# A change to a kernel

A Trainium2 kernel in raw Bass for eight cores. Each change is traced through the code before it is run; then its result is given, and at the end why.

## The inputs

From the reference program:

~~~python
kernel_name = 'mk_vit_tower_d2_tok_img1024_r4_b74220'
~~~

The reference program's inputs, by name, type and shape, before any split over the cores:

~~~text
x: float32 [16, 3, 96, 96]
L0_tok_W1: float32 [768, 256]
L0_tok_b1: float32 [256]
L0_tok_W2: float32 [256, 256]
L0_tok_b2: float32 [256]
L0_attn_qkv_w: float32 [256, 768]
L0_attn_qkv_b: float32 [768]
L0_attn_out_w: float32 [256, 256]
L0_attn_out_b: float32 [256]
L0_attn_w1: float32 [256, 1024]
L0_attn_b1: float32 [1024]
L0_attn_w2: float32 [1024, 256]
L0_attn_b2: float32 [256]
L0_attn_g1: float32 [256]
L0_attn_be1: float32 [256]
L0_attn_g2: float32 [256]
L0_attn_be2: float32 [256]
L0_ffn_shared_up: float32 [2, 128, 256]
L0_ffn_shared_down: float32 [2, 256, 128]
L0_ffn_routed_up: float32 [16, 128, 256]
L0_ffn_routed_down: float32 [16, 256, 128]
L0_ffn_router_w: float32 [16, 256]
L1_attn_Wq: float32 [256, 256]
L1_attn_bq: float32 [256]
L1_attn_Wk: float32 [256, 256]
L1_attn_bk: float32 [256]
L1_attn_Wv: float32 [256, 256]
L1_attn_bv: float32 [256]
L1_attn_Wo: float32 [256, 256]
L1_attn_bo: float32 [256]
L1_ffn_in_proj_w: float32 [4, 768, 256]
L1_ffn_in_proj_b: float32 [4, 768]
L1_ffn_out_proj_w: float32 [4, 256, 256]
L1_ffn_out_proj_b: float32 [4, 256]
L1_ffn_ln1_w: float32 [4, 256]
L1_ffn_ln1_b: float32 [4, 256]
L1_ffn_lin1_w: float32 [4, 1024, 256]
L1_ffn_lin1_b: float32 [4, 1024]
L1_ffn_lin2_w: float32 [4, 256, 1024]
L1_ffn_lin2_b: float32 [4, 256]
L1_ffn_ln2_w: float32 [4, 256]
L1_ffn_ln2_b: float32 [4, 256]
L1_ffn_gate_w: float32 [4, 256]
L1_ffn_gate_b: float32 [4]
~~~

## The kernel

This version passes the check below. Parts that the changes do not touch are left out, as marked.

~~~python
from contextlib import ExitStack
import numpy as np
import concourse.bass as bass
from concourse import mybir
F32 = mybir.dt.float32
ALU = mybir.AluOpType
ACT = mybir.ActivationFunctionType
AX = mybir.AxisListType
P = 128
CORES = 8
IMAGES = 16
IMG = IMAGES // CORES
TOK = 36
T = IMG * TOK
D = 256
C = D // P
# ... lines 17 to 20 left out
FF = 1024
FB = FF // P
W1_PARTS = 3
KW = KP // W1_PARTS
BANK = 512
SHARED, ROUTED, TOPK = 2, 16, 4
MOE = SHARED + ROUTED
EXPERTS, TOP2 = 4, 2
# ... lines 29 to 32 left out
HC = P // HD
HB = HC // 2
STACKS = [3, 3, 3, 3, 2, 2]
STACK = max(STACKS)
# ... lines 37 to 74 left out
    last = f"e{EXPERTS - 1}_qkv"
# ... lines 76 to 86 left out
GROUP = 4
SPAN = 5
HALVES = 2
# ... lines 90 to 92 left out
K_BLOCK = K_IDENT + P
K_HALF = K_BLOCK + P + HC
K_STACK = K_HALF + HB
# ... lines 96 to 99 left out
K_SHAPE = K_GROUP + GROUP
# ... lines 101 to 114 left out
def mix_places():
    first = np.zeros((P, 2, HALVES, IMG, 2, SPAN), np.float32)
# ... lines 117 to 125 left out
def build_tower(nc, patches, weights, biases, rows, residuals, router, gate, be2, constants, out):
# ... lines 127 to 129 left out
    with ExitStack() as ctx:
        def sb(name, shape):
            return ctx.enter_context(nc.sbuf_tensor(name, shape, F32))
        def sem(name):
            return ctx.enter_context(nc.semaphore(name))
        a_bank = [ctx.enter_context(nc.psum_tensor(f"a_bank{i}", [P, BANK], F32)) for i in range(3)]
        s_bank = ctx.enter_context(nc.psum_tensor("s_bank", [P, 2, BANK], F32))
        a_bank += [s_bank[:, 0], s_bank[:, 1]]
        f_bank = [ctx.enter_context(nc.psum_tensor(f"f_bank{i}", [P, BANK], F32)) for i in range(3)]
        w = sb("w", [P, held])
        kc = sb("kc", [P, K_SHAPE])
        bias = sb("bias", [P, nbias])
# ... lines 142 to 156 left out
        xt = sb("xt", [P, C, T])
# ... lines 158 to 195 left out
        xt3 = part(P, C * IMG, STACK, TOK)
        kx = [part(P, C, HB, T) for _ in range(EXPERTS - 1)]
        v_stack = part(STACK * TOK, IMG, D)
        ex = part(PADDED, HEADS, TOK)
        pt = part(STACK * TOK, len(STACKS), PADDED)
# ... lines 201 to 216 left out
        def late_part(*shape, partitions=T):
            nonlocal late
            at, late = late, late + int(np.prod(shape))
            assert late <= late_end
            names = "abc"[:len(shape)]
            return w[0:partitions, at:late].rearrange(
                f"p ({' '.join(names)}) -> p {' '.join(names)}", **dict(zip(names[1:], shape[1:])))
        res_rows = early_part(5, EXPERTS, D)
        out_b, gain1, bias1, bias2, gain2 = (res_rows[:, i] for i in range(5))
# ... lines 226 to 232 stand in the diff
        v_copies = late_part(IMG, D, partitions=STACK * TOK)
        k_sb = late_part(HEADS, HD, partitions=P)
        v_sb = late_part(HD, HEADS, partitions=P)
        qt = sb("qt", [P, EXPERTS, C, PADDED])
# ... lines 237 to 242 left out
        w_dma = {name: sem(f"{name}_dma") for name in source}
        patch_dma, ident_dma, shape_dma, bias_dma, row_dma, gates_dma = (
            sem(n) for n in ("patch_dma", "ident_dma", "shape_dma", "bias_dma", "row_dma", "gates_dma"))
        zeros_set, row_zero = sem("zeros_set"), sem("row_zero")
        first_row_zero, first_row_set = sem("first_row_zero"), sem("first_row_set")
        norm_centred, norm_ready, norm_ready_act = sem("norm_centred"), sem("norm_ready"), sem("norm_ready_act")
        norm_t_full, norm_t_ready = sem("norm_t_full"), sem("norm_t_ready")
        sum_full = sem("sum_full")
        up_full, hid_ready = sem("up_full"), sem("hid_ready")
        var_ready, rstd_ready = sem("var_ready"), sem("rstd_ready")
        residual_ready = sem("residual_ready")
        half_set, dve_step = sem("half_set"), sem("dve_step")
        tok_full, tok_ready = sem("tok_full"), sem("tok_ready")
        ones_set = sem("ones_set")
        qk_full, v_full = sem("qk_full"), sem("v_full")
        elu_exp, elu_ready = sem("elu_exp"), sem("elu_ready")
        vx_ready, q_t_full, q_t_ready = sem("vx_ready"), sem("q_t_full"), sem("q_t_ready")
        kv_full, kv_ready, y_full, y_ready = sem("kv_full"), sem("kv_ready"), sem("y_full"), sem("y_ready")
        y_t_full, y_t_ready = sem("y_t_full"), sem("y_t_ready")
        router_full, router_in, router_exp = sem("router_full"), sem("router_in"), sem("router_exp")
        moe_up_full, moe_gelu = sem("moe_up_full"), sem("moe_gelu")
        shared_full, routed_full, routed_summed = sem("shared_full"), sem("routed_full"), sem("routed_summed")
        rest_step = sem("rest_step")
        rest_out, dve_products, pe_sums = sem("rest_out"), sem("dve_products"), sem("pe_sums")
        q_copied, first_copied, pool_products = sem("q_copied"), sem("first_copied"), sem("pool_products")
        rest_ready, heads_full, heads_in, heads_exp, heads_out = (
            sem(n) for n in ("rest_ready", "heads_full", "heads_in", "heads_exp", "heads_out"))
        mix_full, mix_ready = sem("mix_full"), sem("mix_ready")
        stacked, pads_zero, x_ob_ready = sem("stacked"), sem("pads_zero"), sem("x_ob_ready")
        attn_taken, residual_dma, bias1_ready, x1_gained = (
            sem(n) for n in ("attn_taken", "residual_dma", "bias1_ready", "x1_gained"))
        means_ready, logits_full, gate_in, gate_exp, gate_ready = (
            sem(n) for n in ("means_ready", "logits_full", "gate_in", "gate_exp", "gate_ready"))
        gate_t_full, gate_t_ready, base_full, base_ready = (
# ... lines 277 to 283 stand in the diff
        attn_full, z1_ready, z1_t_full, x1_ready, x1_b_ready = (
            sem(n) for n in ("attn_full", "z1_ready", "z1_t_full", "x1_ready", "x1_b_ready"))
        eup_full, relu_ready = sem("eup_full"), sem("relu_ready")
        gain2_gated, ffn_full, ffn_taken, ffn_centred, acc_ready, out_dma = (
            sem(n) for n in ("gain2_gated", "ffn_full", "ffn_taken", "ffn_centred", "acc_ready", "out_dma"))
        block = ctx.enter_context(nc.Block())
        def weight(name, k, n, cols):
            at = place[name].start + k * n
            return w[:, at + cols.start:at + cols.stop]
        def bc(name, c):
            at = bcol[name][0] + c
            return bias[:, at:at + 1]
        def ident(r, n):
            return kc[r.start:r.stop, K_IDENT + r.start:K_IDENT + r.start + n]
        def k_place(e):
# ... lines 299 to 304 stand in the diff
            return (f_bank[1] if e + 1 < EXPERTS else a_bank[2])[0:T, 0:D]
        ffn_bank = [f_bank[1], a_bank[0], f_bank[2], f_bank[0]]
        def routed_place(r):
            if r < ROUTED - 2:
                return [a_bank[0], a_bank[4], a_bank[1], a_bank[3]][r // 2 % 4][0:T, D * (r % 2):D * (r % 2 + 1)]
            return [a_bank[3], f_bank[0]][r - (ROUTED - 2)][0:T, 0:D]
        rows_of = [slice(ROW * i, ROW * i + TOK) for i in range(IMG)]
        toks_of = [slice(TOK * i, TOK * (i + 1)) for i in range(IMG)]
# ... lines 313 to 326 left out
        rstd_of_attn = [first_root + n for n in (0, 1, 3, 5)]
        rstd_of_ffn = [first_root + n for n in (2, 4, 6, 7)]
        @block.sync
# ... lines 330 to 335 stand in the diff
            sp.dma_start(kc[:, K_IDENT:K_BLOCK], constants[:, K_IDENT:K_BLOCK]).then_inc(ident_dma, 16)
            for _ in range(2):
                load(next(names))
            sp.dma_start(kc[:, K_BLOCK:], constants[:, K_BLOCK:]).then_inc(shape_dma, 16)
            for dst, src in ((rt, router), (gt, gate), (be2_rows, be2)):
                sp.dma_start(dst[:], src).then_inc(gates_dma, 16)
# ... lines 342 to 357 stand in the diff
        @block.gpsimd
        def _(pool):
            t = Tally(pool)
# ... lines 361 to 375 left out
            for i in range(IMG):
                for c in range(C):
                    nc.gpsimd.tensor_copy(vx[:, c, i, P:], kc[tokens, K_IMAGE + i:K_IMAGE + i + 1]
                                          .to_broadcast([T, HC])).then_inc(ones_set, 1)
# ... lines 380 to 384 left out
            nc.gpsimd.tensor_tensor(heads_prod[:, on_pool], q_sb[:, on_pool].unsqueeze(2).to_broadcast(cube),
                                    k_sb.unsqueeze(1).to_broadcast(cube), ALU.mult).then_inc(pool_products, 1)
            pool.wait_ge(first_copied, 2)
# ... lines 388 to 406 stand in the diff
                pool.wait_ge(x1_gained, e + 1)
                pool.wait_ge(bias1_ready, 1)
                nc.gpsimd.tensor_tensor(x1_b[e % 2], x1_b[e % 2], bias1[:, e], ALU.add).then_inc(x1_b_ready, 1)
            def gain2_gate(e):
# ... lines 411 to 421 stand in the diff
            gain2_gate(1)
            for e in range(EXPERTS - 2):
                root(1)
# ... lines 425 to 430 left out
        def _(pe):
            t = Tally(pe)
            def wait_weight(name):
                pe.wait_ge(w_dma[name], 16)
            def project(o, lhs, name, n, cols, kn=C, start=True, stop=True):
                for k in range(kn):
                    last = nc.tensor.matmul(o, lhs[:, k], weight(name, k, n, cols),
                                            start=start and k == 0, stop=stop and k == kn - 1)
                return last
# ... lines 440 to 458 left out
            stay_warm(f_bank[0], "load")
            tok_bank = [a_bank[1], a_bank[0]]
            pe.wait_ge(patch_dma, 16)
            for part in range(W1_PARTS):
# ... lines 463 to 469 left out
                if part < W1_PARTS - 1:
                    stay_warm(f_bank[0], f"part{part}")
# ... lines 472 to 475 left out
            for k in range(C):
                pe.wait_ge(tok_ready, k + 1)
                last = nc.tensor.matmul(total, xt[:, k], weight("tok_w2", k, D, slice(0, D)), start=False, stop=k == C - 1)
# ... lines 479 to 487 left out
            for j, full in ((1, qk_full), (2, v_full), (0, qk_full)):
                project(qkv_bank[j], xt, "l0_qkv", 3 * D, slice(D * j, D * (j + 1)), start=False).then_inc(full, 1)
# ... lines 490 to 516 left out
            project(total, xt, "l0_out", D, slice(0, D), start=False).then_inc(sum_full, 1)
# ... lines 518 to 607 left out
            project(k_first, x_first, "l1_qkv", 3 * D, slice(D, 2 * D), start=False).then_inc(heads_full, 1)
# ... lines 609 to 614 left out
            for k in range(C):
                for r, f in quarters:
                    nc.tensor.matmul(q_rest_bank[r], x_rest[:, k, r], weight("l1_qkv", k, 3 * D, f),
                                     start=False, stop=k == C - 1)
            project(k_rest, x_rest, "l1_qkv", 3 * D, slice(D, 2 * D), start=False).then_inc(heads_full, 1)
            project(v_first, x_first, "l1_qkv", 3 * D, slice(2 * D, 3 * D), start=False).then_inc(heads_full, 1)
# ... lines 621 to 631 left out
            project(v_rest, x_rest, "l1_qkv", 3 * D, slice(2 * D, 3 * D), start=False).then_inc(heads_full, 1)
# ... lines 633 to 640 left out
            at = weight("mix_at", 0, 0, slice(0, MIX_COLUMNS - HALVES * IMG * 2 * TOK)).rearrange(
                "p (o f i b m) -> p o f i b m", o=2, f=HALVES, i=IMG, b=2)
            at_rest = weight("mix_at", 0, 0, slice(MIX_COLUMNS - HALVES * IMG * 2 * TOK, MIX_COLUMNS)).rearrange(
                "p (f c) -> p f c", f=HALVES)
            columns = mixed.rearrange("p (i b m) -> p i b m", i=IMG, b=2)
            def mix(n):
                first = TOK * n // (2 * GROUP)
                for f in range(HALVES):
                    last = nc.tensor.matmul(columns[P // 2 * f:P // 2 * (f + 1), :, :, first:first + SPAN],
# ... lines 650 to 656 left out
            stay_warm(f_bank[1], "rest")
# ... lines 658 to 664 left out
            stay_warm(f_bank[1], "back")
            wait_weight("l1_out")
            pe.wait_ge(mix_ready, 1)
            project(total, xt, "l1_out", D, slice(0, D), start=False).then_inc(sum_full, 1)
            stay_warm(f_bank[0], "norm4")
            norm_transposed()
            t.more(norm_t_ready, C)
            def project_qk(e, first=0, stop=2 * C):
                wait_weight(f"e{e}_qkv")
                for j in range(first, stop):
                    is_q, c = divmod(j, C)
                    o = [k_place, q_place][is_q](e)[:, T * c:T * (c + 1)]
                    f = D * (1 - is_q) + P * c
                    for k in range(C):
                        last = nc.tensor.matmul(o, weight(f"e{e}_qkv", k, 3 * D, slice(f, f + P)), xt[:, k],
                                                start=k == 0, stop=k == C - 1)
                    if c == C - 1:
                        last.then_inc([ek_full, eq_full][is_q], 1)
            def project_first_v(i):
                pe.wait_ge(stacked, 1)
                for k in range(C):
                    last = nc.tensor.matmul(a_bank[2][0:STACK * TOK, D * i:D * (i + 1)],
                                            xt3[:, IMG * k + i].rearrange("p s t -> p (s t)"),
# ... lines 688 to 705 stand in the diff
                    for i in range(IMG):
                        for b in range(2):
                            r = slice(P // 2 * b, P // 2 * (b + 1))
                            last = nc.tensor.matmul(s_bank[ROW * i:ROW * (i + 1), b, HB * TOK * c:HB * TOK * (c + 1)],
                                                    qt[r, e, c, TOK * i:TOK * i + ROW], kx[e][r, c, :, toks_of[i]],
                                                    start=True, stop=True)
                            if c == C - 1 and i == IMG - 1:
# ... lines 713 to 719 stand in the diff
                    o = a_bank[g // 4][0:n * TOK, PADDED * (g % 4):PADDED * (g % 4 + 1)]
                    last = nc.tensor.transpose(o, ex[:, STACK_AT[g]:STACK_AT[g] + n].rearrange("p n k -> p (n k)"),
                                               ident(slice(0, PADDED), PADDED))
                    if g in (3, len(STACKS) - 1):
                        last.then_inc(p_t_full, 1)
            def probs_values(e):
                pe.wait_ge(ev_ready, e + 1)
                if e == 2:
                    pe.wait_ge(base_ready, 1)
                for g, n in enumerate(STACKS):
                    if g in (0, 4):
                        pe.wait_ge(p_t_ready, 2 * e + g // 4 + 1)
                    f = slice(HD * STACK_AT[g], HD * (STACK_AT[g] + n))
                    for i in range(IMG):
                        last = nc.tensor.matmul(a_bank[2][rows_of[i], f], pt[0:n * TOK, g, rows_of[i]],
                                                v_stack[0:n * TOK, i, f], start=True, stop=True)
                last.then_inc(o_full, 1)
            def transpose_out(e):
                pe.wait_ge(o_ready, IMG * (e + 1))
# ... lines 739 to 742 left out
            def project_out(e):
                wait_weight(f"e{e}_out")
                o = a_bank[0][0:T, 0:D]
                for k in range(C):
                    pe.wait_ge(o_t_ready, C * e + k + 1)
                    product = nc.tensor.matmul(o, ot[:, k], weight(f"e{e}_out", k, D, slice(0, D)),
# ... lines 749 to 754 left out
                transpose_tokens(a_bank[0], z).then_inc(z1_t_full, 1)
            def up(e, j):
                wait_weight(f"e{e}_up")
# ... lines 758 to 766 stand in the diff
                    product = nc.tensor.matmul(up_place(j), weight(f"e{e}_up", k, FF, slice(P * j, P * (j + 1))), x1[:, k],
                                               start=k == 0, stop=k == C - 1)
                product.then_inc(eup_full, 1)
            def down(e, j):
                wait_weight(f"e{e}_down")
                o, last = down_place(e), e == EXPERTS - 1
                if j == 0 and last:
                    pe.wait_ge(o_ready, IMG * EXPERTS)
                    pe.wait_ge(x1_b_ready, EXPERTS)
                    nc.tensor.matmul(o, ident(tokens, T), x1_b[e % 2], start=True, stop=False)
                elif j == 0 and e:
                    pe.wait_ge(ffn_taken, e)
                pe.wait_ge(relu_ready, FB * e + j + 1)
                product = nc.tensor.matmul(o, hid[:, j], weight(f"e{e}_down", j, D, slice(0, D)),
                                           start=j == 0 and not last, stop=j == FB - 1)
# ... lines 782 to 788 stand in the diff
                pe.wait_ge(gates_dma, 16 * 3)
# ... lines 790 to 796 stand in the diff
                last = nc.tensor.matmul(f_bank[0][0:T, 0:EXPERTS], xm_t[:, c].rearrange("p i t -> p (i t)"), gt[:, c],
# ... lines 798 to 829 stand in the diff
                up(e, 2)
                if n < EXPERTS:
                    transpose_out(n)
# ... lines 833 to 850 stand in the diff
                    transpose_probs(n + 1)
                up(e, 7)
                down(e, 5)
                if n < EXPERTS:
                    transpose_z1(n)
            for j in range(FB - 2, FB):
                down(EXPERTS - 1, j)
        @block.scalar
        def _(act_e):
            t = Tally(act_e)
            a = nc.scalar
            act_e.dma_start(xp[:], patches).then_inc(patch_dma, 16)
            nc.scalar.preload_act_table_set("silu_and_others")
            act_e.dma_start(bias[:], biases).then_inc(bias_dma, 16)
            act_e.wait_ge(row_zero, 1)
            act_e.dma_start(row[0:1], rows.unsqueeze(0)).then_inc(row_dma, 16)
            def features(o, c):
                return o[:, T * c:T * (c + 1)]
            def scale_chunk():
                t.more(norm_centred)
                act_e.wait_ge(rstd_ready, rstd_of_norm[t.n[norm_centred.name] - 1])
                a.activation(z[:, P:], centred[:, P:], ACT.Identity, scale=rstd[:, 0:1]).then_inc(norm_ready_act, 1)
            def norm_taken(g=None, b=None):
                scale_chunk()
                t.more(norm_t_full)
                if g:
                    a.activation(xt[:, 0], features(a_bank[1], 0), ACT.Identity, scale=bc(g, 0), bias=bc(b, 0)
                                 ).then_inc(norm_t_ready, 1)
                else:
                    a.activation(xt[:, 0], features(a_bank[1], 0), ACT.Copy).then_inc(norm_t_ready, 1)
                t.more(norm_t_full)
            act_e.wait_ge(bias_dma, 16)
            for c in range(C):
                act_e.wait_ge(tok_full, c + 1)
                a.activation(xt[:, c], [a_bank[1], a_bank[0]][c][:, 0:T], ACT.Silu, bias=bc("tok_b1", c)).then_inc(tok_ready, 1)
            norm_taken("g1", "be1")
            nc.scalar.preload_act_table_set("exp_and_others")
            for n, j in enumerate((1, 0)):
                f, bank = slice(D * j, D * (j + 1)), [a_bank[0], f_bank[1]][j][0:T, 0:D]
                act_e.wait_ge(qk_full, n + 1)
                a.activation(qk_e[:, f], bank, ACT.Exp).then_inc(elu_exp, 1)
                a.activation(qk_pos[:, f], bank, ACT.Relu).then_inc(elu_exp, 1)
            act_e.wait_ge(q_t_full, 1)
            a.activation(xt[:].rearrange("p c t -> p (c t)"), a_bank[1][:, 0:C * T], ACT.Copy).then_inc(q_t_ready, 1)
            act_e.wait_ge(y_t_full, 1)
            y_t = a_bank[1][:, 0:C * PADDED].rearrange("p (c r) -> p c r", c=C)
            for i in range(IMG):
                a.activation(xt[:, :, toks_of[i]], y_t[:, :, rows_of[i]], ACT.Copy).then_inc(y_t_ready, 1)
            norm_taken("g2", "be2")
            nc.scalar.preload_act_table_set("gelu_and_others")
            for j in range(FB):
                act_e.wait_ge(up_full, j + 1)
                a.activation(hid[:, j], ffn_bank[j % len(ffn_bank)][:, 0:T], ACT.Gelu, bias=bc("l0_b1", j)).then_inc(hid_ready, 1)
            nc.scalar.preload_act_table_set("exp_and_others")
            norm_taken()
            act_e.wait_ge(router_in, 1)
            a.activation(probs[:], a_bank[3][0:T, 0:ROUTED], ACT.Exp, bias=lim[:, 0:1]).then_inc(router_exp, 1)
            for g in range(MOE // 2):
                act_e.wait_ge(moe_up_full, g + 1)
                a.activation(act_t[:, 2 * g:2 * g + 2].rearrange("p e t -> p (e t)"), f_bank[g % 3][:, 0:2 * T], ACT.Gelu
# ... lines 911 to 913 left out
            for c in range(C):
                t.more(norm_t_full)
                if c == 0:
                    a.activation(x_first[:, c].rearrange("p (b t) -> p b t", b=2),
                                 a_bank[1][:, 0:FIRST].unsqueeze(1).to_broadcast([P, 2, FIRST]), ACT.Copy
                                 ).then_inc(norm_t_ready, 1)
                    a.activation(x_rest[:, c].rearrange("p (a t) -> p a t", a=HEADS),
                                 a_bank[1][:, FIRST:T].unsqueeze(1).to_broadcast([P, HEADS, REST]), ACT.Copy
                                 ).then_inc(rest_ready, 1)
            act_e.wait_ge(heads_full, 1)
            a.activation(k_sb.rearrange("p a d -> p (a d)"), f_bank[1][:, 0:D], ACT.Copy).then_inc(first_copied, 1)
            act_e.wait_ge(heads_full, 4)
            a.activation(v_sb, f_bank[2][:, 0:D].rearrange("p (a d) -> p d a", d=HD), ACT.Copy).then_inc(first_copied, 1)
            for n, own in enumerate((not_on_pe, on_pe)):
                act_e.wait_ge(heads_in, n + 1)
                a.activation(hs[:, own], hs[:, own], ACT.Exp, scale=HD ** -0.5).then_inc(heads_exp, 1)
            act_e.wait_ge(mix_full, 1)
            a.activation(xt[:], mixed.rearrange("p (m c) -> p c m", c=C), ACT.Copy).then_inc(mix_ready, 1)
            norm_taken()
            def queries(e):
                act_e.wait_ge(eq_full, e + 1)
                if e == 0:
                    act_e.wait_ge(pads_zero, 2)
# ... lines 937 to 947 stand in the diff
            def probs_t(e):
                act_e.wait_ge(p_t_full, 2 * e + 1)
                a.activation(pt[:, 0:4].rearrange("p g q -> p (g q)"), a_bank[0][0:STACK * TOK, 0:4 * PADDED], ACT.Copy
                             ).then_inc(p_t_ready, 1)
                act_e.wait_ge(p_t_full, 2 * e + 2)
                m = STACKS[-1] * TOK
                a.activation(pt[0:m, 4:].rearrange("p g q -> p (g q)"), a_bank[1][0:m, 0:2 * PADDED], ACT.Copy
                             ).then_inc(p_t_ready, 1)
            def outputs_t(e):
                act_e.wait_ge(o_t_full, e + 1)
                for c in range(C):
                    o_t = a_bank[1][:, PADDED * c:PADDED * c + ROW * IMG].rearrange("p (i r) -> p i r", r=ROW)[:, :, 0:TOK]
                    a.activation(ot[:, c].rearrange("p (i t) -> p i t", t=TOK), o_t, ACT.Identity,
                                 bias=bc(f"e{e}_bv", c)).then_inc(o_t_ready, 1)
            def affine1(e):
                act_e.wait_ge(z1_t_full, e + 1)
                for c in range(C):
# ... lines 965 to 1012 stand in the diff
                if n < EXPERTS:
                    affine1(n)
        @block.vector
        def _(dve):
# ... lines 1017 to 1027 left out
            def normalised(src, dst):
                t.more(rstd_ready)
                return v.tensor_scalar(dst, src, mv[:, 0, 0:1], rstd[:, 0:1], ALU.subtract, ALU.mult)
            def norm(src):
# ... lines 1032 to 1034 left out
                v.tensor_scalar(z[:, 0:P], centred[:, 0:P], rstd[:, 0:1], None, ALU.mult).then_inc(norm_ready, 1)
            def norm_taken(g=None, b=None):
                t.more(norm_t_full, C)
                if g:
                    v.tensor_scalar(xt[:, 1], a_bank[3][:, 0:T], bc(g, 1), bc(b, 1), ALU.mult, ALU.add
                                    ).then_inc(norm_t_ready, 1)
                else:
                    v.tensor_copy(xt[:, 1], a_bank[3][:, 0:T]).then_inc(norm_t_ready, 1)
            def select(values, least, first, count, ne, work):
                above, equal, nth = work[:, 0, 0:ne], work[:, 1, 0:ne], work[:, 2, 0:ne]
                step(v.tensor_scalar(above, values, least, None, ALU.is_gt))
                step(v.tensor_scalar(equal, values, least, None, ALU.is_equal))
                step(v.tensor_reduce(lim[:], above, AX.X, ALU.add))
                step(v.tensor_tensor_scan(nth, first, equal, 0.0, ALU.mult, ALU.add))
                step(v.tensor_scalar(nth, nth, lim[:, 0:1], None, ALU.add))
                step(v.scalar_tensor_tensor(nth, nth, float(count), equal, ALU.is_le, ALU.mult))
# ... lines 1051 to 1057 left out
            v.tensor_scalar(var_eps[:, 0:1], mv[:, 0, 1:2], 1 + LN_EPS, LN_EPS ** 2, ALU.mult, ALU.add
# ... lines 1059 to 1065 left out
            v.tensor_scalar(xa[:], total, mv[:, 0, 0:1], rstd[:, 1:2], ALU.subtract, ALU.mult).then_inc(residual_ready, 1)
# ... lines 1067 to 1073 left out
            for i in range(IMG):
                v.tensor_scalar(vx[:, :, i, 0:P], f_bank[2][0:T, 0:D].rearrange("p (c f) -> p c f", f=P),
                                kc[tokens, K_IMAGE + i:K_IMAGE + i + 1], None, ALU.mult).then_inc(vx_ready, 1)
# ... lines 1077 to 1087 left out
            v.tensor_tensor(y.rearrange("p (c s d) -> p c s d", c=C, d=HD),
                            o[:, :, 0:P].rearrange("p c (s d) -> p c s d", d=HD),
                            d2.unsqueeze(3).to_broadcast([PADDED, C, HC, HD]), ALU.mult).then_inc(y_ready, 1)
# ... lines 1091 to 1124 left out
            v.tensor_copy(x_first[:, 1].rearrange("p (b t) -> p b t", b=2),
                          a_bank[3][:, 0:FIRST].unsqueeze(1).to_broadcast([P, 2, FIRST])).then_inc(norm_t_ready, 1)
            v.tensor_copy(x_rest[:, 1].rearrange("p (a t) -> p a t", a=HEADS),
                          a_bank[3][:, FIRST:T].unsqueeze(1).to_broadcast([P, HEADS, REST])).then_inc(rest_ready, 1)
# ... lines 1129 to 1135 left out
            def masked(own, values):
                cube = [P, own.stop - own.start, GROUP, HD]
                v.tensor_tensor(omask[:, own], values.unsqueeze(2).to_broadcast(cube),
                                share[:, own].unsqueeze(3).to_broadcast(cube), ALU.mult).then_inc(heads_out, 1)
# ... lines 1140 to 1144 left out
            v.tensor_tensor(pe_prod, q_sb[:, on_pe].rearrange("p a d -> p d a").unsqueeze(3).to_broadcast(cube),
                            heads_of(f_bank[1][:, 0:D]).rearrange("p b d -> p d b").unsqueeze(2).to_broadcast(cube),
                            ALU.mult).then_inc(dve_products, 1)
            dve.wait_ge(heads_full, 3)
            rest_q = heads_prod[:, HALF, 0:HEADS // 4]
            v.tensor_tensor(rest_q, heads_of(f_bank[0][:, 0:D // 4]),
                            kc[:, K_ROLE:K_GROUP].unsqueeze(2).to_broadcast(quarter), ALU.mult).then_inc(rest_step, 1)
            dve.wait_ge(rest_step, 1)
            step(v.tensor_reduce(q_rest, rest_q.rearrange("p a d -> p d a"), AX.X, ALU.add))
            step(v.tensor_tensor(heads_prod[:, HALF], q_rest.unsqueeze(1).to_broadcast(square),
                                 heads_of(s_bank[:, 1, 0:D]), ALU.mult))
# ... lines 1156 to 1163 left out
            v.tensor_tensor(heads_prod[:, HALF], hs[:, HALF].unsqueeze(1).to_broadcast(square),
                            heads_of(f_bank[0][:, 0:D]).rearrange("p b d -> p d b"), ALU.mult)
# ... lines 1166 to 1168 left out
            v.tensor_tensor(pe_prod, hs[:, on_pe].rearrange("p a b -> p b a").unsqueeze(3).to_broadcast(cube),
                            heads_of(f_bank[2][:, 0:D]).unsqueeze(2).to_broadcast(cube), ALU.mult).then_inc(dve_products, 1)
            step(v.tensor_reduce(hlim, hs, AX.X, ALU.add))
            step(v.reciprocal(hlim, hlim))
            group = kc[:, K_GROUP:K_SHAPE]
            v.tensor_tensor(share, hlim[:, 0:HALF].unsqueeze(2).to_broadcast([P, HALF, GROUP]),
                            group.unsqueeze(1).to_broadcast([P, HALF, GROUP]), ALU.mult)
            step(v.tensor_reduce(heads_o[:, HALF], heads_prod[:, HALF], AX.X, ALU.add))
            v.scalar_tensor_tensor(omask_rest, heads_o[:, HALF].unsqueeze(1).to_broadcast([P, GROUP, HD]), hlim[:, HALF:],
                                   group.unsqueeze(2).to_broadcast([P, GROUP, HD]), ALU.mult, ALU.mult).then_inc(rest_out, 1)
# ... lines 1179 to 1189 left out
            tr = xt[:].rearrange("p c (i t) -> p (c i) t", t=TOK)
            v.tensor_copy(xt3[:], tr.unsqueeze(2).to_broadcast([P, C * IMG, STACK, TOK])).then_inc(stacked, 1)
            step(v.tensor_reduce(xm[:].rearrange("p c i -> p (c i)"), tr, AX.X, ALU.add))
            v.tensor_scalar(xm_t[:].rearrange("p c i t -> p (c i) t"),
                            xm[:].rearrange("p c i -> p (c i)").unsqueeze(2).to_broadcast([P, C * IMG, TOK]),
                            1.0 / TOK, None, ALU.mult).then_inc(means_ready, 1)
# ... lines 1196 to 1202 stand in the diff
                    dve.wait_ge(o_full, e)
                    copies = v_copies
                v.tensor_tensor(v_stack[:], copies,
# ... lines 1206 to 1212 stand in the diff
                                           ALU.add, ALU.mult).then_inc(k_ready, 1)
            def shift_scores(e):
                dve.wait_ge(scores_full, 2 * (e + 1))
                s4 = s_bank[0:PADDED, :, 0:C * HB * TOK].rearrange("p b (n k) -> p b n k", k=TOK)
                m3 = mx[:].rearrange("p (b n) -> p b n", b=2)
                step(v.tensor_reduce(m3, s4, AX.X, ALU.max))
                v.tensor_tensor(ex[:].rearrange("p (b n) k -> p b n k", b=2), s4,
                                m3.unsqueeze(3).to_broadcast([PADDED, 2, C * HB, TOK]), ALU.subtract
                                ).then_inc(scores_in, 1)
# ... lines 1222 to 1225 left out
            def normalise_out(e):
                dve.wait_ge(o_full, e + 1)
                for r in rows_of:
                    v.tensor_tensor(on[r].rearrange("p (n d) -> p n d", d=HD),
                                    a_bank[2][r, 0:D].rearrange("p (n d) -> p n d", d=HD),
                                    ex_sum[r].unsqueeze(2).to_broadcast([TOK, HEADS, HD]), ALU.mult).then_inc(o_ready, 1)
# ... lines 1232 to 1237 left out
            def attn_normalised(n):
# ... lines 1239 to 1241 left out
                v.tensor_scalar(z[:], attn_sum, mv[:, 0, 0:1], rstd[:, 0:1], ALU.subtract, ALU.mult).then_inc(z1_ready, 1)
# ... lines 1243 to 1250 left out
            def accumulate(e):
                ffn = ffn_sum if e + 1 < EXPERTS else down_place(e)
                dve.wait_ge(gain2_gated, e + 1)
                v.scalar_tensor_tensor(xe[:], ffn, mv[:, 1, 0:1], gain2[:, e], ALU.subtract, ALU.mult
# ... lines 1255 to 1261 left out
                v.scalar_tensor_tensor(acc[:], xe[:], rstd[:, 1:2], acc[:], ALU.mult, ALU.add).then_inc(acc_ready, 1)
            dve.wait_ge(pads_zero, 2)
            v.memset(lg[:], -3e38)
            keys(0)
            shift_scores(0)
            values(0)
            sums(0)
            dve.wait_ge(logits_full, 1)
# ... lines 1270 to 1281 stand in the diff
                    normalise_out(n)
                if e:
                    ffn_norm(e - 1)
                else:
                    keep = select(lg[:, 0:EXPERTS], top[:, TOP2 - 1:TOP2], kc[tokens, K_FIRST:K_FIRST + EXPERTS], TOP2,
# ... lines 1287 to 1290 left out
                    v.scalar_tensor_tensor(gw[:], gw[:], lim[:, 0:1], keep, ALU.mult, ALU.mult).then_inc(gate_ready, 1)
# ... lines 1292 to 1297 left out
                    attn_normalised(n)
                if e == 0:
                    dve.wait_ge(base_full, 1)
                    v.tensor_tensor(acc[:], a_bank[2][0:T, 0:D], h[:], ALU.add).then_inc(base_ready, 1)
# ... lines 1302 to 1307 stand in the diff
    k = w.shape[0] // P
    return w.reshape(k, P, -1).transpose(1, 0, 2).reshape(P, -1)
def head_columns(order):
    return np.concatenate([np.arange(HD * n, HD * (n + 1)) for n in order])
def kernel(**inputs):
# ... lines 1313 to 1331 left out
    for e in range(EXPERTS):
# ... lines 1333 to 1335 left out
        w[f"e{e}_qkv"] = np.concatenate([iw[:, 0:2 * D], iw[:, 2 * D:][:, order]], axis=1)
        w[f"e{e}_out"] = f["out_proj_w"].T[order]
        w[f"e{e}_up"], w[f"e{e}_down"] = f["lin1_w"].T, f["lin2_w"].T
        vectors |= {f"e{e}_bq": ib[0:D], f"e{e}_bk": ib[D:2 * D], f"e{e}_bv": ib[2 * D:][order],
# ... lines 1340 to 1346 left out
    shared = {
# ... lines 1348 to 1350 left out
        "residuals": np.tile(np.concatenate([a[f"L1_ffn_{n}"].reshape(-1) for n in (
# ... lines 1352 to 1366 left out
~~~

## The check

Each version is built for the chip and then run in the instruction-level simulator with its race detector on. The run must end, and the outputs must be finite and agree with the reference within bounds. A version can fail by a data race, a semaphore race, a deadlock, NaN or inf, wrong values, a read of memory that it has not written, or a refusal by the build. The simulator fills memory that was never written with NaN and refuses most reads of bytes that still belong to an earlier tile.

## Change 1, to the kernel above

~~~diff
--- before.py
+++ after.py
@@ -226,7 +226,6 @@
         x_ob = early_part(EXPERTS, D)
         x1_b = [late_part(D) for _ in range(2)]
         kx.append(late_part(C, HB, T, partitions=P))
-        kt = late_part(EXPERTS, C, T, partitions=P)
         attn_sum = late_part(D)
         ffn_sum = late_part(D)
         v_tok = late_part(D)
@@ -277,7 +276,8 @@
             sem(n) for n in ("gate_t_full", "gate_t_ready", "base_full", "base_ready"))
         ek_full, eq_full, ev_full, ev_ready = (sem(n) for n in ("ek_full", "eq_full", "ev_full", "ev_ready"))
         ev_copied, ev_dma = sem("ev_copied"), sem("ev_dma")
-        k_copied, q_ready, k_ready = sem("k_copied"), sem("q_ready"), sem("k_ready")
+        q_ready, k_ready = sem("q_ready"), sem("k_ready")
+        first_v_full = sem("first_v_full")
         scores_full, scores_in, exp_ready, p_t_full, p_t_ready = (
             sem(n) for n in ("scores_full", "scores_in", "exp_ready", "p_t_full", "p_t_ready"))
         o_full, o_ready, o_t_full, o_t_ready = (sem(n) for n in ("o_full", "o_ready", "o_t_full", "o_t_ready"))
@@ -299,6 +299,8 @@
             return [a_bank[3], f_bank[1], f_bank[2], a_bank[4]][e][:, 0:C * T]
         def q_place(e):
             return a_bank[1][:, 0:C * T] if e == 0 else [f_bank[1], f_bank[2], a_bank[4]][e - 1][:, C * T:2 * C * T]
+        def v_place(e):
+            return [a_bank[0], f_bank[0], a_bank[2]][e - 1][0:T, 0:D]
         def up_place(j):
             return [f_bank[0], f_bank[2]][j % 2][:, 0:T]
         def down_place(e):
@@ -330,6 +332,13 @@
         def _(sp):
             def load(name):
                 sp.dma_start(w[:, place[name]], weights[:, source[name]]).then_inc(w_dma[name], 16)
+            def replicate_v(e):
+                sp.wait_ge(ev_copied, e)
+                if e > 1:
+                    sp.wait_ge(ev_ready, e)
+                for i in range(IMG):
+                    for s in range(STACK):
+                        sp.dma_start(v_copies[TOK * s:TOK * (s + 1), i], v_tok[toks_of[i]]).then_inc(ev_dma, 16)
             names = iter(source)
             for k in range(W1_PARTS):
                 load(next(names))
@@ -342,16 +351,17 @@
             for name in names:
                 if name == "e1_qkv":
                     sp.wait_ge(sum_full, 3)
-                    sp.dma_start(res_rows.rearrange("p a b c -> p (a b c)"), residuals).then_inc(residual_dma, 16)
-                if name == f"e{EXPERTS - 1}_qkv":
+                    for i in (0, 2, 3, 1, 4):
+                        n = EXPERTS * D
+                        sp.dma_start(res_rows[:, i].rearrange("p b c -> p (b c)"), residuals[:, n * i:n * (i + 1)]
+                                     ).then_inc(residual_dma, 16)
+                if name == f"e{EXPERTS - 1}_out":
                     sp.wait_ge(sum_full, 4)
+                if name == f"e{EXPERTS - 1}_up":
+                    replicate_v(1)
                 load(name)
-            for e in range(1, EXPERTS):
-                sp.wait_ge(ev_copied, e)
-                sp.wait_ge(ev_ready, e)
-                for i in range(IMG):
-                    for s in range(STACK):
-                        sp.dma_start(v_copies[TOK * s:TOK * (s + 1), i], v_tok[toks_of[i]]).then_inc(ev_dma, 16)
+            for e in range(2, EXPERTS):
+                replicate_v(e)
             sp.wait_ge(acc_ready, EXPERTS)
             sp.dma_start(out, acc[:]).then_inc(out_dma, 16)
             sp.wait_ge(out_dma, 16)
@@ -388,19 +398,13 @@
             pool.wait_ge(heads_exp, 1)
             nc.gpsimd.tensor_tensor(heads_prod[:, on_pool], hs[:, on_pool].unsqueeze(2).to_broadcast(cube),
                                     v_sb.unsqueeze(1).to_broadcast(cube), ALU.mult).then_inc(pool_products, 1)
-            pool.wait_ge(residual_dma, 16)
+            pool.wait_ge(residual_dma, 16 * 5)
             nc.gpsimd.tensor_tensor(bias1, bias1, bias2, ALU.add).then_inc(bias1_ready, 1)
             root()
             pool.wait_ge(norm_ready, 5)
             pool.wait_ge(norm_ready_act, 5)
             for e in range(EXPERTS):
                 nc.gpsimd.tensor_tensor(x_ob[:, e], z[:], out_b[:, e], ALU.add).then_inc(x_ob_ready, 1)
-            def keys(e):
-                pool.wait_ge(k_copied, e)
-                for c in range(C):
-                    nc.gpsimd.tensor_tensor(kx[e][:, c], kt[:, e, c].unsqueeze(1).to_broadcast([P, HB, T]),
-                                            kc[:, K_HALF:K_STACK].unsqueeze(2).to_broadcast([P, HB, T]), ALU.mult
-                                            ).then_inc(k_ready, 1)
             def residual1(e):
                 pool.wait_ge(z1_ready, e + 1)
                 nc.gpsimd.tensor_tensor(x1_b[e % 2], z[:], gain1[:, e], ALU.mult).then_inc(x1_gained, 1)
@@ -411,11 +415,8 @@
                 pool.wait_ge(gate_ready, 1)
                 nc.gpsimd.tensor_tensor(gain2[:, e], gain2[:, e], gw[:, e:e + 1].to_broadcast([T, D]), ALU.mult
                                         ).then_inc(gain2_gated, 1)
-            keys(1)
             root()
-            keys(2)
             residual1(0)
-            keys(3)
             gain2_gate(0)
             root()
             residual1(1)
@@ -688,18 +689,19 @@
                                             weight("e0_qkv", k, 3 * D, slice(2 * D, 3 * D)),
                                             start=k == 0, stop=k == C - 1)
                 if i == IMG - 1:
-                    last.then_inc(ev_full, 1)
+                    last.then_inc(first_v_full, 1)
             def project_v(e):
-                pe.wait_ge(o_ready, IMG * e)
-                project(a_bank[2][0:T, 0:D], xt, f"e{e}_qkv", 3 * D, slice(2 * D, 3 * D)).then_inc(ev_full, 1)
+                if e == 2:
+                    pe.wait_ge(gate_in, 1)
+                if e == 3:
+                    pe.wait_ge(o_ready, IMG * 2)
+                wait_weight(f"e{e}_qkv")
+                project(v_place(e), xt, f"e{e}_qkv", 3 * D, slice(2 * D, 3 * D)).then_inc(ev_full, 1)
             def scores(e):
                 if e == 0:
                     pe.wait_ge(pads_zero, 2)
                 else:
                     pe.wait_ge(scores_in, e)
-                if e == 2:
-                    pe.wait_ge(k_copied, 3)
-                    pe.wait_ge(q_ready, C * EXPERTS)
                 pe.wait_ge(k_ready, C * (e + 1))
                 for c in range(C):
                     pe.wait_ge(q_ready, C * e + c + 1)
@@ -713,7 +715,9 @@
                                 last.then_inc(scores_full, 1)
             def transpose_probs(e):
                 pe.wait_ge(exp_ready, e + 1)
-                if e:
+                if e == 0:
+                    pe.wait_ge(ev_copied, 1)
+                else:
                     pe.wait_ge(attn_taken, e)
                     pe.wait_ge(o_t_ready, C * e)
                 for g, n in enumerate(STACKS):
@@ -758,9 +762,9 @@
                 if FB * e + j >= 2:
                     pe.wait_ge(relu_ready, FB * e + j - 1)
                 elif j == 0:
-                    pe.wait_ge(gate_in, 1)
+                    pe.wait_ge(ev_copied, 2)
                 else:
-                    pe.wait_ge(k_copied, 2)
+                    pe.wait_ge(k_ready, C * 3)
                     pe.wait_ge(q_ready, C * 3)
                 for k in range(C):
                     pe.wait_ge(x1_ready, C * e + k + 1)
@@ -782,7 +786,7 @@
                 if j == FB - 1:
                     product.then_inc(ffn_full, 1)
             def gates_transposed():
-                pe.wait_ge(ev_copied, 2)
+                pe.wait_ge(ev_copied, 3)
                 pe.wait_ge(gate_ready, 1)
                 nc.tensor.transpose(a_bank[2][0:EXPERTS, 0:T], gw[:], ident(tokens, T)).then_inc(gate_t_full, 1)
             def gated_bias():
@@ -790,7 +794,7 @@
                 pe.wait_ge(gate_t_ready, 1)
                 nc.tensor.matmul(a_bank[2][0:T, 0:D], gw_t[:], be2_rows[:], start=True, stop=True).then_inc(base_full, 1)
             project_qk(0)
-            project_first_v(0)
+            project_v(1)
             add_bias(f_bank[0][0:T, 0:EXPERTS], "gate_b")
             pe.wait_ge(means_ready, 1)
             for c in range(C):
@@ -798,32 +802,34 @@
                                         start=False, stop=c == C - 1)
             last.then_inc(logits_full, 1)
             scores(0)
-            project_qk(1)
+            project_first_v(0)
             project_first_v(1)
+            project_qk(1, 0, 2)
             transpose_probs(0)
+            project_qk(1, 2, 4)
+            probs_values(0)
             project_qk(2, 0, 1)
-            probs_values(0)
             scores(1)
-            project_qk(2, 1, 2)
             transpose_out(0)
-            project_v(1)
+            project_qk(2, 1, 3)
             project_out(0)
-            project_qk(2, 2, 4)
-            pe.wait_ge(scores_in, 2)
-            project_qk(3, 0, 1)
+            project_qk(2, 3, 4)
             transpose_probs(1)
-            project_qk(3, 1, 3)
+            project_v(2)
             transpose_z1(0)
-            project_qk(3, 3, 4)
             for e in range(EXPERTS):
                 n = e + 1
                 if n < EXPERTS:
                     probs_values(n)
+                else:
+                    down(e - 1, FB - 2)
                 up(e, 0)
-                if e:
+                if 0 < e < EXPERTS - 1:
                     down(e - 1, FB - 2)
+                if n == EXPERTS:
+                    down(e - 1, FB - 1)
                 up(e, 1)
-                if e:
+                if 0 < e < EXPERTS - 1:
                     down(e - 1, FB - 1)
                 if n + 1 < EXPERTS:
                     scores(n + 1)
@@ -833,18 +839,21 @@
                 down(e, 0)
                 up(e, 3)
                 down(e, 1)
-                if n + 1 < EXPERTS:
-                    project_v(n + 1)
+                if e == 0:
+                    project_v(3)
                 if n < EXPERTS:
                     project_out(n)
                 up(e, 4)
                 down(e, 2)
                 if e == 0:
                     gates_transposed()
+                    pe.wait_ge(scores_in, 3)
+                    project_qk(3, 0, 2)
                 up(e, 5)
                 down(e, 3)
                 if e == 0:
                     gated_bias()
+                    project_qk(3, 2, 4)
                 up(e, 6)
                 down(e, 4)
                 if n + 1 < EXPERTS:
@@ -937,11 +946,6 @@
                 for c in range(C):
                     a.activation(qt[:, e, c, 0:T], features(q_place(e), c), ACT.Identity, bias=bc(f"e{e}_bq", c)
                                  ).then_inc(q_ready, 1)
-            def keys(e):
-                act_e.wait_ge(eq_full, e + 1)
-                for c in range(C):
-                    k = a.activation(kt[:, e, c], features(k_place(e), c), ACT.Identity, bias=bc(f"e{e}_bk", c))
-                k.then_inc(k_copied, 1)
             def exponentials(e):
                 act_e.wait_ge(scores_in, e + 1)
                 a.activation(ex[:], ex[:], ACT.Exp, scale=HD ** -0.5).then_inc(exp_ready, 1)
@@ -965,48 +969,46 @@
                     a.activation(x1[:, c], features(a_bank[0], c), ACT.Identity, scale=bc(f"e{e}_g1", c),
                                  bias=bc(f"e{e}_be1", c)).then_inc(x1_ready, 1)
             def copy_v(e):
-                act_e.wait_ge(ev_full, e + 1)
+                act_e.wait_ge(ev_full, e)
                 if e > 1:
                     act_e.wait_ge(ev_dma, 16 * IMG * STACK * (e - 1))
-                a.activation(v_tok, a_bank[2][0:T, 0:D], ACT.Copy).then_inc(ev_copied, 1)
+                a.activation(v_tok, v_place(e), ACT.Copy).then_inc(ev_copied, 1)
             def relu(e, j):
                 act_e.wait_ge(eup_full, FB * e + j + 1)
                 a.activation(hid[:, j], up_place(j), ACT.Relu, bias=bc(f"e{e}_b1", j)).then_inc(relu_ready, 1)
             queries(0)
+            copy_v(1)
             exponentials(0)
-            keys(1)
             probs_t(0)
             queries(1)
             act_e.wait_ge(gate_in, 1)
             a.activation(gw[:], gw[:], ACT.Exp).then_inc(gate_exp, 1)
             outputs_t(0)
-            copy_v(1)
             exponentials(1)
-            keys(2)
+            queries(2)
             probs_t(1)
-            queries(2)
+            copy_v(2)
             affine1(0)
             for e in range(EXPERTS):
                 n = e + 1
                 relu(e, 0)
-                if e == 0:
-                    keys(3)
                 relu(e, 1)
-                if e == 0:
-                    queries(3)
                 relu(e, 2)
                 if n < EXPERTS:
                     outputs_t(n)
                 relu(e, 3)
                 if n + 1 < EXPERTS:
                     exponentials(n + 1)
-                    copy_v(n + 1)
+                if e == 0:
+                    copy_v(3)
                 relu(e, 4)
                 if e == 0:
                     act_e.wait_ge(gate_t_full, 1)
                     a.activation(gw_t[:], a_bank[2][0:EXPERTS, 0:T], ACT.Copy).then_inc(gate_t_ready, 1)
                 relu(e, 5)
                 relu(e, 6)
+                if e == 0:
+                    queries(3)
                 if n + 1 < EXPERTS:
                     probs_t(n + 1)
                 relu(e, 7)
@@ -1196,7 +1198,7 @@
             def values(e):
                 m = STACK * TOK
                 if e == 0:
-                    dve.wait_ge(ev_full, 1)
+                    dve.wait_ge(first_v_full, 1)
                     copies = a_bank[2][0:m, :].rearrange("p (i f) -> p i f", i=IMG)
                 else:
                     dve.wait_ge(ev_dma, 16 * IMG * STACK * e)
@@ -1206,7 +1208,10 @@
                                 kc[0:m, K_STACK:K_IMAGE].unsqueeze(1).to_broadcast([m, IMG, D]), ALU.mult
                                 ).then_inc(ev_ready, 1)
             def keys(e):
-                dve.wait_ge(ek_full, e + 1)
+                if e:
+                    dve.wait_ge(eq_full, e + 1)
+                else:
+                    dve.wait_ge(ek_full, 1)
                 for c in range(C):
                     v.scalar_tensor_tensor(kx[e][:, c], k_place(e)[:, T * c:T * (c + 1)].unsqueeze(1).to_broadcast([P, HB, T]),
                                            bc(f"e{e}_bk", c), kc[:, K_HALF:K_STACK].unsqueeze(2).to_broadcast([P, HB, T]),
@@ -1270,12 +1275,14 @@
             step(v.tensor_copy(lg[:, 0:EXPERTS], f_bank[0][0:T, 0:EXPERTS]))
             step(v.max(top[:], lg[:]))
             v.tensor_scalar(gw[:], lg[:, 0:EXPERTS], top[:, 0:1], None, ALU.subtract).then_inc(gate_in, 1)
+            keys(1)
             normalise_out(0)
             shift_scores(1)
+            values(1)
             attn_norm(0)
             attn_normalised(0)
+            keys(2)
             sums(1)
-            values(1)
             for e in range(EXPERTS):
                 n = e + 1
                 if n < EXPERTS:
@@ -1302,6 +1309,8 @@
                 if n + 1 < EXPERTS:
                     values(n + 1)
                     sums(n + 1)
+                if e == 0:
+                    keys(3)
             ffn_norm(EXPERTS - 1)
             accumulate(EXPERTS - 1)
 def chunks(w):
~~~

### Trace

1. The diff, hunk by hunk.
   - `kt` leaves the late region, so later late parts move down by `EXPERTS*C*T` = 4·2·72 = 576 columns.
   - `k_copied` goes and `first_v_full` arrives.
   - `v_place(e)` puts v1 in `a_bank[0]`, v2 in `f_bank[0]` and v3 in `a_bank[2]`.
   - SP gets `replicate_v`, five residual DMAs, and the `sum_full` 4 wait moved from `e3_qkv` to `e3_out`.
   - Pool loses `keys` and waits for `residual_dma` 80.
   - PE: `project_v`, `scores`, `transpose_probs`, `up`, `gates_transposed` change waits. The projections are reordered, and `project_qk(3)` moves into trip 0.
   - ACT loses `keys`; `copy_v` and `queries` move.
   - DVE does `keys(1..3)`, reading PSUM directly.

2. Residuals. Five DMAs each add 16. Pool waits for `16 * 5` = 80, the full sum, so no partial count can pass. Each slice `residuals[:, n*i:n*(i+1)]` with n = 4·256 = 1024 matches `res_rows[:, i]`. `out_b`, `bias1`, `bias2` and `gain1` are read on Pool after that wait. `gain2` reaches DVE through `gain2_gated`.

3. SP order. Can `replicate_v(1)`, placed before the `e3_up` load, block a weight that its own wait needs? It needs `ev_copied` 1, so `copy_v(1)`, so `ev_full` 1, so the `e1_qkv` weight. That weight starts after `sum_full` 3, well before. ACT has only `queries(0)` in front. No cycle. `e3_qkv` may now land before `sum_full` 4. Which bytes it overlays is set in lines 37 to 114, left out; this remains unknown.

4. v staging. `copy_v(2)` waits for `ev_dma` 16·2·3·1 = 96, all six copies of v1. `replicate_v(2)` waits for `ev_copied` 2 and `ev_ready` 2, that is `values(0)` and `values(1)`, so `v_copies` has been read. `copy_v(3)` waits for 192, and `values(3)` for 288. The counts are exact totals.

5. v banks.
   - v1 in `a_bank[0]`: `transpose_probs(0)` waits for `ev_copied` 1 before it overwrites the bank.
   - v2 in `f_bank[0]`: the logits are read by `step(v.tensor_copy(lg...))` before `gate_in`, which `project_v(2)` awaits. `up(0,0)` then waits for `ev_copied` 2.
   - v3 in `a_bank[2]`: `o_ready` 4 means `normalise_out(1)` is done. `gates_transposed` waits for `ev_copied` 3.
   Each overwrite has its wait.

6. Deadlock, start. PE `transpose_probs(0)` needs `exp_ready` 1; ACT reaches it after `copy_v(1)`, whose producer precedes `scores(0)`. DVE `keys(1)` needs `eq_full` 2 from `project_qk(1, 2, 4)`, before `probs_values(0)`. `transpose_probs(1)` needs `attn_taken` 1, behind DVE `values(1)`, whose copies depend only on v1. `queries(2)` needs `eq_full` 3, issued before `transpose_probs(1)`. These chains advance.

7. Deadlock, trip 0. PE waits for `scores_in` 3 before `project_qk(3, 0, 2)`. DVE's `shift_scores(2)` stands in omitted lines. The printed tail after the `base_full` wait holds only the add into `acc`, `values`, `sums` and `keys(3)`, so it must precede that wait. `project_qk(3, 2, 4)` precedes `up(0,6)`, so ACT's `queries(3)` after `relu(0,6)` and DVE's `keys(3)` find `eq_full` 4. No cycle shows. The last trip runs `down(2,6)`, `up(3,0)`, `down(2,7)`, `up(3,1)`. These need relu counts 23, 23, 24 and 24, all from relus before `affine1(3)`.

8. The removed guard in `scores(2)`: `pe.wait_ge(k_copied, 3)` and `q_ready, C * EXPERTS`. k3 and q3 lie in `a_bank[4]`, which is `s_bank[:, 1]`. They are now written after `scores_in` 3, so scores(2) is consumed. Does `scores(3)` overwrite them too early? For c = 0 it awaits only `q_ready` 7, while ACT may read chunk 1, columns 216:288 of the same bank. But PE issues `up(1,1)` first, which needs `relu_ready` 8, and relu(0,7) follows `queries(3)` on ACT. `up(1,0)` also needs x1 from `affine1(1)`, later still on ACT. ScalarE's queue is strict FIFO. k3 is closed by `k_ready` 8.

9. `up(0,1)` writes `f_bank[2]`, where k2 and q2 lie. It waits for `k_ready` 6 and `q_ready` 6, both full. `down(0,0)` writes `f_bank[1]`; `scores(1)` already waited for `k_ready` 4 and all of `q_ready` 4. These overwrites are safe.

10. The engine change for keys. The old ACT `keys(e)` and ACT `queries(e)` were in one queue. Now DVE runs `kx[e][:, c]` from `k_place(e)`, and ACT runs `qt[:, e, c, 0:T]` from `q_place(e)`. For e = 1 both are in `f_bank[1]`: k at columns 0:144, q at 144:288, all 128 partitions. Is there an order?
    - DVE waits for `eq_full` 2 (`if e: dve.wait_ge(eq_full, e + 1)`).
    - ACT waits for `eq_full` 2 in `queries`, and printed lines show no `k_ready` wait there.
    - DVE shows no `q_ready` wait.
    Both are released by one increment. ACT's `probs_t(0)` in front is fed by transposes issued before `project_qk(1, 2, 4)`, so it does not reliably separate them.

11. The same holds for e = 2 in `f_bank[2]` (`keys(2)` after `attn_normalised(0)`, `queries(2)` after `exponentials(1)`) and for e = 3 in `a_bank[4]`. Expert 0 is free of it: k0 is in `a_bank[3]` and q0 in `a_bank[1]`. The Trainium skill's PSUM page states that two engines on one bank and quadrant collide even when both read and their columns are disjoint, and that an ordering between them is needed. The columns differ, so a byte-only check would see two reads and no conflict. Whether the simulator's detector counts read against read is not shown.

12. Operand legality of DVE `keys`: one PSUM tensor input, one SBUF tensor, a [P,1] scalar and an fp32 SBUF output. The code already uses this form for e = 0. `kx[3]` is written by DVE before `scores(3)` reads it under `k_ready` 8.

13. Weighing. The semaphore counts and waits close on the printed lines, and no cycle is found. The remaining fault is the unordered ACT and DVE access to one PSUM bank for experts 1 to 3, met first at `keys(1)` against `queries(1)` on `f_bank[1]`. The early `e3_qkv` load adds an unseen risk of the same kind. The forecast is a bank conflict, held with moderate confidence because both accesses are reads.

Verdict before the run: it fails with a data race (chance of passing: 45 in 100).

### Result

The version failed with a data race.

~~~text
PsumBankConflict: PSUM bank conflict (core 0): DVE READ(f_bank1) and the earlier Activation READ(f_bank1) both use PSUM bank 6, partitions 0-31, and nothing orders them: the earlier instruction is Activation instruction #54 and engine DVE is only synchronized with Activation instructions through #50.
Prior Instruction I-1336 : ACT Activation out=[dt.float32@qt_set+300:[[800, 128], [1, 72]]] in=[dt.float32@f_bank1_set+216:[[512, 128], [1, 72]], dt.float32@bias_set+37:[[90, 128], [1, 1]], 1, 0] func=ActivationFunctionType.Identity  update:S[q_ready]++1
Current Instruction I-1697 : DVE TensorScalarPtr wait:S[eq_full]>=2 out=[dt.float32@scratch_set+1008:[[4096, 128], [1, 288]]] in=[dt.float32@f_bank1_set:[[512, 128], [0, 4], [1, 72]], dt.float32@bias_set+38:[[90, 128], [1, 1]], dt.float32@kc_set+264:[[550, 128], [1, 4], [0, 72]]] op0=AluOpType.add reverse0=False op1=AluOpType.mult reverse1=False apply_transpose=False is_tensor_scalar_addr=False is_scalar_tensor_tensor=True is_tensor_tensor_scan=False negate_second_output=False  update:S[k_ready]++1
~~~

## Trying a fix

Step 10 found this fault. `keys(1)` on DVE, held only by `eq_full` 2, reads `f_bank[1]`, while ACT #54, chunk 1 of `queries(1)`, reads column 216; DVE knows ACT only through #50. Step 11's `f_bank[2]` and `a_bank[4]` need the same `q_ready` wait.

~~~diff
--- before.py
+++ after.py
@@ -1211,4 +1211,5 @@
                 if e:
                     dve.wait_ge(eq_full, e + 1)
+                    dve.wait_ge(q_ready, C * (e + 1))
                 else:
                     dve.wait_ge(ek_full, 1)
~~~

The counts 4, 6 and 8 cover both query chunks of experts 1, 2 and 3, so each DVE read follows the last ACT read of that bank. ACT reaches `queries(1)`, `queries(2)` and `queries(3)` on work that DVE finishes before the matching `keys`, so no cycle shows on the printed lines. The remaining risk is a hidden second fault, such as the early `e3_qkv` load or the shifted late parts; it weighs less than the closed fault. Chance of passing: 82 in 100.

The patched version passed the check.

The pass confirms that the `q_ready` wait closes the reported conflict and that no cycle forms; the patched version was not run on a chip. It cures the fault and keeps `keys` on DVE. Experts 2 and 3 were not tested alone. The forecast's "last ACT read of that bank" holds for query reads only: ACT's `relu(0, 1)` reads `f_bank[2]` later.

## Why change 1 failed

The deciding rule is in the message and in the Trainium skill's PSUM page: two engines on one bank and quadrant conflict, even when both only read and their columns are disjoint. Before the change, ACT's single FIFO queue read both k and q for experts 1 to 3, and Pool multiplied from `kt` in SBUF. That page measured ScalarE reads against VectorE reads raising the error, mostly with wrong data, so a chip is harmed when the reads overlap (not run).

The trace in hindsight. Step 10 decided it, and it holds.

Step 11's doubt is settled: the detector does count a read against a read. The pairs it names for experts 2 and 3 have the same shape, but the message reports only expert 1; the patched version orders all three with one line.

Step 3's early `e3_qkv` load rested on left-out lines. The patched version keeps that load where the change put it and passes, so the simulator found no fault in it; that says nothing about a chip. Step 7 placed `shift_scores(2)` by inference from omitted lines, and the pass agrees that trip 0 does not deadlock.

To carry over. When a PSUM read moves from one engine to another, list every other engine that reads or writes the same bank and quadrant, and require an ordering, or separate banks or quadrants, even where the columns are disjoint and all accesses are reads.
